# A change to a kernel

A Trainium2 kernel in raw Bass. Each change is traced through the code before it is run; then its result is given, and at the end why.

## The inputs

From the reference program:

~~~python
kernel_name = 'mk_gnn_ffn_d1_gnn_r8_d2da37'
~~~

The reference program's inputs, by name, type and shape:

~~~text
x: float32 [6250, 256]
src: int32 [200000]
dst: int32 [200000]
L0_gnn_W1: float32 [256, 256]
L0_gnn_b1: float32 [256]
L0_gnn_W2: float32 [256, 256]
L0_gnn_b2: float32 [256]
L0_gnn_W3: float32 [256, 256]
L0_gnn_b3: float32 [256]
L0_ffn_attention_mask: float32 [8, 1, 1, 512]
L0_ffn_wr: float32 [256, 1]
L0_ffn_br: float32 [1]
L0_ffn_w1: float32 [256, 1024]
L0_ffn_b1: float32 [1024]
L0_ffn_w2: float32 [1024, 256]
L0_ffn_b2: float32 [256]
~~~

## The kernel

This version passes the check below. Parts that the changes do not touch are left out, as marked.

~~~python
from contextlib import ExitStack
import math
import numpy as np
import concourse.bass as bass
from concourse import mybir
ALU = mybir.AluOpType
ACT = mybir.ActivationFunctionType
AX = mybir.AxisListType
F32 = mybir.dt.float32
F16 = mybir.dt.float16
I32 = mybir.dt.int32
RED = bass.bass_isa.ReduceOp
P = 128
D = 256
HALVES = D // P
N = 6250
TILES = -(-N // P)
NP = TILES * P
LAST = N - (TILES - 1) * P
E = 200000
EJ = 13
ET = P * EJ
# ... lines 23 to 29 stand in the diff
DWIN = TD * P // W
# ... lines 31 to 36 stand in the diff
    reach = [math.sqrt(min(d, N) / N) for d in (BASE[w], BASE[w] + WIDTH[w])]
    n = E * (reach[1] - reach[0])
    return math.ceil((n + MARGIN * math.sqrt(n)) / P)
QUOTA = [quota(w) for w in range(WN)]
DSTEPS = sum(QUOTA[:SPARSE0])
CHD = -(-DSTEPS // P)
SSTEPS = sum(QUOTA[SPARSE0:])
CHS = -(-SSTEPS // P)
# ... lines 45 to 48 left out
SFIRST = [sum(QUOTA[SPARSE0:SPARSE0 + i]) for i in range(TS + 1)]
# ... lines 50 to 58 left out
RUNS = runs_of(0, DWIN) + runs_of(SPARSE0, WN)
# ... lines 60 to 67 left out
BWIN = 16
EVACS = DWIN // W
PER_TILE = P // BWIN
ASLOTS = 3
# ... lines 72 to 77 stand in the diff
PAIRS = TILES // PAIR_TILES
BLK = 448
HID = 4 * D
HM = HID // P
# ... lines 82 to 108 stand in the diff
SPARSE_STEP = {q: sum(QUOTA[SPARSE0 + Q[p] - TD] for p in SPARSE_Q if p < q) for q in SPARSE_Q}
TILE_PAIR = [FIRST[P // W * n] // 2 for n in range(TD)] + [NPAIR]
# ... lines 111 to 121 left out
    return due
DUE = due_units()
# ... lines 124 to 130 stand in the diff
    for i, u in enumerate(table):
        out.setdefault(u, []).append(i)
# ... lines 133 to 142 stand in the diff
EXTRA_INS = by_unit(EXTRA_IN_AT)
FETCHES = by_unit(FETCH_AT)
# ... lines 145 to 147 left out
TABLES = 14 + 2 * len(RUNS)
def build(nc, x, dst_rows, edges, gw, gb, wr, br, w1, b1, w2, b2, out):
    ctx = ExitStack()
    with ctx:
# ... lines 152 to 161 left out
        small, smalli = sb("small", [P, 24]), sb("smalli", [P, 8], I32)
# ... lines 163 to 167 left out
def graph(nc, ctx, space, ones, route, small, smalli, b1_sb, br_b, x, dst_rows, edges, gw, gb, wr, br, b1, b2, turned_xn):
    def sb(name, shape, dt=F32):
        return ctx.enter_context(nc.sbuf_tensor(name, shape, dt))
    def sem(name):
        return ctx.enter_context(nc.semaphore(name))
    def dram(name, shape, dt=F32):
        return nc.dram_tensor(name, shape, dt, kind="Internal").ap()
    area_a, area_b, area_r, area_t, area_g, area_w = (space[n][:] for n in ("a", "b", "ring", "tables", "rows", "work"))
    adj = dram("adj", (TD, P, TILES * P), F16)
    lo_dram = dram("lo_dram", (WCOLS, P))
    tab_dram = dram("tab_dram", (WN, 3))
    deg_dram = dram("deg_dram", (NP, 1))
# ... lines 180 to 187 stand in the diff
    at = 5 * SBASE // 2
    high16 = area_a[:, at:at + SSTEPS * 8].bitcast(F16).rearrange("p (s n) -> p s n", n=16)
# ... lines 190 to 197 left out
    found_rows = area_g[:, 0:WCOLS * P].rearrange("p (k e) -> p k e", k=WCOLS)
    lo_row = area_g[:, WCOLS * P:WCOLS * P + WN + 1]
# ... lines 200 to 208 stand in the diff
    at = SBASE + SBASE // 2
    ohi = area_t[:, at:at + RING * WC].bitcast(F16).rearrange("p (r i n) -> p r i n", r=RING, i=2)
    olo = area_t[:, at + RING * WC:at + RING * (WC + P)].bitcast(F16).rearrange("p (r n i) -> p r n i", r=RING, i=2)
    at = TILES * P // 2
    xn = area_t[:, at:at + KC * D].rearrange("p (i d) -> p i d", i=KC)
# ... lines 214 to 220 stand in the diff
    ep = area_w[:, 0:2 * D].rearrange("p (i d) -> p i d", i=2)
    u_sb = area_w[:, 2 * D:4 * D].rearrange("p (i d) -> p i d", i=2)
    xt = area_w[:, 2 * D:4 * D].rearrange("p (i d) -> p i d", i=2)
    fresh = area_w[:, 4 * D:6 * D].rearrange("p (i f n) -> p i f n", i=2, f=HALVES)
    x_again = area_w[:, 4 * D:6 * D].rearrange("p (i d) -> p i d", i=2)
    nodes = area_b.rearrange("p (t d) -> p t d", t=TILES)
    hh = [a.bitcast(F16).rearrange("p (t d) -> p t d", t=TILES) for a in (area_a, area_b, area_a)]
    hots_area = sb("hots", [P, HOTS, P], F16)
    hots_f = hots_area[:].rearrange("p s n -> p (s n)").bitcast(F32)
    turned, zeros = hots_f[:, 0:D], hots_f[:, 2 * D:3 * D]
    junk = [hots_f[:, i:i + P].bitcast(F16) for i in (D, D + P, 5 * D, 5 * D + P)]
    absw = hots_f[:, 3 * D:5 * D].rearrange("p (k n) -> p k n", k=HALVES)
    key_s, src_s = sb("key_s", [P, CHS * P]), sb("src_s", [P, CHS * P], I32)
    gw_sb, gb_sb = sb("gw_sb", [P, 3, HALVES, D]), sb("gb_sb", [P, 3, HALVES])
    ident, ident16, ones16 = sb("ident", [P, P]), sb("ident16", [P, P], F16), sb("ones16", [P, P], F16)
    zeros16 = sb("zeros16", [P, P], F16)
    iota16, iota_two, iota_four = sb("iota16", [P, WC], F16), sb("iota_two", [P, P, 2], F16), sb("iota_four", [P, P], F16)
# ... lines 238 to 244 left out
    first_j, per_tile = sb("first_j", [P, EJ]), sb("per_tile", [P, EJ])
    before, running = sb("before", [1, P]), sb("running", [P, P])
# ... lines 247 to 252 left out
    part_f = sb("part_f", [P, 1])
    degw, degs, by_tile = sb("degw", [P, (WCOLS - 1) * W]), sb("degs", [16, TS * 8]), sb("by_tile", [TILES, P])
# ... lines 255 to 261 stand in the diff
        "p_carry", "p_tiles", "p_steps", "p_order", "p_colsum", "low_out", "table_out"))
    row_in = [sem(f"row_in{k}") for k in range(WCOLS)]
    pair_in = [sem(f"pair_in{c}") for c in range(CH)]
    x_in = [sem(f"x_in{g}") for g in range(GROUPS)]
# ... lines 266 to 272 stand in the diff
        "more_step", "more_in", "more_hot", "more_sum", "more_out", "over", "passed"))
    (agg_d, spot, g_used, part_sum, summed, turned_s, relued, product_s, hi_s, lo_s) = (sem(n) for n in (
        "dense_sum", "spot", "gathered_used", "part_sum", "summed", "tile_turned", "relued", "product", "high", "low"))
    a_stored = [sem(f"a_stored{i}") for i in range(ASLOTS)]
    a_in = [sem(f"a_in{i}") for i in range(ASLOTS + 1)]
    g_in = [sem(f"g_in{i}") for i in range(GR)]
    e_in = [sem(f"e_in{i}") for i in range(2)]
    e_scaled = sem("extra_scaled")
    rows_out = [sem(f"rows_out{l}") for l in range(3)]
    xa_in = [sem(f"xa_in{i}") for i in range(2)]
    (m_v, m_p, stat_s, root_s, norm_s, xt_t, xt_o) = (sem(n) for n in (
        "m_max", "m_all", "stat_step", "root", "xn_ready", "xn_turned", "xt_out"))
    x_added, xt_st = sem("x_added"), [sem(f"xt_stored{i}") for i in range(2)]
# ... lines 286 to 293 stand in the diff
    colsum = pw[1][:, 0, 0:D]
# ... lines 295 to 309 stand in the diff
            def done(ins, name=None):
                steps["all"] += 1
                if name:
                    steps[name] = steps["all"]
                ins.then_inc(c_dve, 1)
                dve.wait_ge(c_dve, steps["all"])
# ... lines 316 to 321 left out
            done(dve.memset(zeros16[:], 0.0))
# ... lines 323 to 329 stand in the diff
            dve.wait_ge(c_init, 2)
            done(dve.tensor_copy(ident16[:], ident[:]))
            done(dve.memset(before[:, 0:1], -1.0))
            dve.wait_ge(p_carry, 1)
            done(dve.tensor_tensor_scan(before[:, 1:P], by_rows[0:1, 0:P - 1], ident[0:1, 1:P], -1.0, ALU.max, ALU.max), "before")
            dve.wait_ge(p_carry, 2)
# ... lines 336 to 342 stand in the diff
            group_scale(1)
            falls = larger[:].rearrange("p j w -> p (j w)").bitcast(F32)[:, 0:ET - 1]
# ... lines 345 to 347 left out
            done(dve.tensor_tensor(order, order, carry, ALU.max), "order")
# ... lines 349 to 408 left out
            def turned_picks():
                for i, (c, k) in enumerate(DSPANS):
                    done(dve.tensor_scalar(span_base[:, i:i + 1], step_base[:, c:c + 1], float(-W * P * k), None, ALU.add))
                    done(dve.tensor_scalar(turned_pick[:, i, :], iota_four[:], span_base[:, i:i + 1], None, ALU.is_equal),
# ... lines 413 to 419 stand in the diff
                done(dve.tensor_tensor(excess_row[0:1], excess_row[0:1], quota_row[0:1], ALU.subtract))
# ... lines 421 to 429 left out
                done(dve.tensor_scalar(rounds_f[:, 1:2], rounds_f[:, 1:2], 1.0, None, ALU.add))
                done(dve.tensor_scalar(rounds_f[:, 0:1], rounds_f[:, 0:1], 1.0, None, ALU.max))
# ... lines 432 to 438 stand in the diff
                done(dve.tensor_reduce(small[:, 2:3], colsum, AX.X, ALU.max), "bound squared")
                done(dve.scalar_tensor_tensor(absw, gw_sb[:, 1], -1.0, gw_sb[:, 1], ALU.mult, ALU.max), "magnitudes 1")
# ... lines 441 to 458 left out
            def sum_tile(q):
# ... lines 460 to 472 left out
                dve.scalar_tensor_tensor(tile, bank(q)[:, 0:D], f, ep[:, q % 2], ALU.mult, ALU.add).then_inc(part_sum, 1)
                dve.wait_ge(part_sum, q + 1)
                dve.scalar_tensor_tensor(tile, bank(q)[:, D:2 * D], f, tile, ALU.mult, ALU.add).then_inc(summed, 1)
            def low_tile(q):
                l, t = q // TILES + 1, Q[q]
# ... lines 478 to 493 stand in the diff
                dve.tensor_reduce(small[:, 18:19], peaks, AX.X, ALU.max).then_inc(m_v, 1)
                dve.wait_ge(m_p, 1)
# ... lines 496 to 545 left out
            def upto(limit):
                for u in range(at["u"] + 1, limit + 1):
                    for q in SUMS.get(u, ()):
                        sum_tile(q)
                        if q >= 2 * TILES:
                            add_x(q)
                            if q % KC == KC - 1:
                                norm_group((q - 2 * TILES) // KC)
                    for q in LOWS.get(u, ()):
# ... lines 555 to 562 stand in the diff
            done(dve.tensor_tensor(absw, gw_sb[:, 0], gw_sb[:, 0], ALU.mult), "squares")
# ... lines 564 to 607 left out
            while j < NPAIR:
                one_hots(j)
# ... lines 610 to 616 stand in the diff
                n = len(BATCHES[b])
# ... lines 618 to 620 left out
                for i in range(n):
                    pe.transpose(ag[0][:, i * P:i * P + P], key_f[:, i], ident[:])
                    mm = pe.transpose(ag[1][:, i * P:i * P + P], slo_f[:, i], ident[:])
                mm.then_inc(batch_t, 1)
            def turn_first(g):
# ... lines 626 to 628 left out
                for f in range(HALVES):
                    mm = pe.transpose(px[:, f * P:(f + 1) * P], nodes[:, g, f * P:(f + 1) * P], ident[:])
                mm.then_inc(l_t, 1)
            def product_first(g):
                pe.wait_ge(l_o, g + 1)
# ... lines 634 to 640 stand in the diff
            def first_products(until):
# ... lines 642 to 645 left out
            def step(s):
# ... lines 647 to 653 left out
                pe.matmul(pw[v % 2][:, h, half * WC:half * WC + WC], olo[:, j % RING, :, i], ohi[:, j % RING, i],
                          start=s == FIRST[w], stop=s == FIRST[w + 1] - 1, skip_group_check=True).then_inc(used, 1)
            def pair(j):
                for s in range(2 * j, min(2 * j + 2, DSTEPS)):
                    step(s)
# ... lines 659 to 687 stand in the diff
                    if i == 0:
                        pe.matmul(bank(q), ident16[:], hh[l][:, t, :], start=True, stop=False)
                    else:
                        g = SPARSE_STEP[q] + i - 1
                        pe.wait_ge(g_in[g % GR], 16 * (g // GR + 1))
                        pe.wait_ge(spot, g + 1)
# ... lines 694 to 700 stand in the diff
            def product(q):
                l = q // TILES + 1
                pe.wait_ge(relued, q + 1)
                pe.wait_ge(lo_s, q)
                for f in range(HALVES):
                    mm = pe.matmul(ph[:, 0:D], fresh[:, q % 2, f, :], gw_sb[:, l, f, :], start=f == 0, stop=f == HALVES - 1)
                mm.then_inc(product_s, 1)
            def turn_x(i):
                if i % KC == 0:
                    pe.wait_ge(norm_s, i // KC + 1)
# ... lines 711 to 717 stand in the diff
                with pe.Fori(0, again):
                    with pe.Fori(0, inner):
                        pe.reg_add(n, n, 1)
# ... lines 721 to 730 stand in the diff
                while at["u"] < limit:
# ... lines 732 to 755 left out
            for j in range(EJ):
                pe.wait_ge(c_dve, steps[f"larger {j}"])
                for k in range(WCOLS):
                    m = P if k < WCOLS - 1 else TS
                    mm = pe.matmul(counted[0:m, k:k + 1], larger[:, j, k * P:k * P + m], ones16[:, 0:1], start=False,
# ... lines 761 to 768 left out
            for c in range(CH):
                for n_done, (i, (e, k)) in enumerate((i, s) for i, s in enumerate(SPANS) if s[0] == c):
                    pe.matmul(of_steps[:, c, :], pick[:, i], low_thr[:, k, :], start=n_done == 0, stop=False,
                              skip_group_check=True)
                mm = pe.matmul(of_steps[:, c, :], offset_f[:, c * P:c * P + P], ident[0:1, 0:2], start=False, stop=True,
# ... lines 774 to 831 left out
        def _(act):
# ... lines 833 to 853 left out
            def put_first(t):
                act.wait_ge(l_t, t + 1)
                if t:
                    act.wait_ge(l_mm, t)
# ... lines 858 to 869 stand in the diff
                    act.wait_ge(agg_d, n - ASLOTS + 1)
                    act.wait_ge(a_stored[n % ASLOTS], 16 * (n // ASLOTS))
                act.wait_ge(used, FIRST[v * W + W])
# ... lines 873 to 887 left out
            def high(q):
                l, t = q // TILES + 1, Q[q]
                act.wait_ge(product_s, q + 1)
                act.activation(hh[l][:, t, 0:D], ph[:, 0:D], ACT.Copy, scale=factor[:, l, t:t + 1]).then_inc(hi_s, 1)
# ... lines 892 to 894 left out
            def xt_out(i):
# ... lines 896 to 902 stand in the diff
                    with act.Fori(0, inner):
                        act.reg_add(n, n, 1)
# ... lines 905 to 913 stand in the diff
                    for q in TURNS.get(u, ()):
                        relu(q)
                    for q in LOWS.get(u, ()):
                        if q == TILES:
                            act.wait_ge(c_dve, steps["factors 2"])
                        high(q)
                    if u in SPILL_AT:
                        spill(SPILL_AT.index(u))
                    for q in EXTRAS.get(u, ()):
                        extra_scaled(q)
                    for i in X_TURNS.get(u, ()):
                        xt_out(i)
                    for q in SUMS.get(u, ()):
                        if q >= 2 * TILES and q % KC == KC - 1:
                            root_x((q - 2 * TILES) // KC)
                at["u"] = max(at["u"], limit)
# ... lines 930 to 941 left out
            put_first(TILES - 1)
# ... lines 943 to 949 stand in the diff
            act.wait_ge(c_dve, steps["rounds"])
# ... lines 951 to 954 left out
            act.activation(dinv, ag[0][:, 0:TILES], ACT.Sqrt, bias=one_sb[:]).then_inc(rooted, 1)
# ... lines 956 to 967 stand in the diff
            pool.wait_ge(c_init, 1)
# ... lines 969 to 971 left out
            pool.iota(thr_f[:, 0:SPARSE0], pattern=[[W, SPARSE0]], base=0, channel_multiplier=0, **small_ok).then_inc(c_pool, 1)
# ... lines 973 to 983 left out
            for a, b in RUNS:
                q, s = QUOTA[a], slice(STEP_AT[a], STEP_AT[a] + QUOTA[a] * (b - a))
                pool.iota(base_i[:, s].rearrange("p (w i) -> p w i", i=q), pattern=[[WIDTH[a], b - a], [0, q]], base=BASE[a],
                          channel_multiplier=0).then_inc(c_pool, 1)
                pool.iota(offset_f[:, s].rearrange("p (w i) -> p w i", i=q), pattern=[[0, b - a], [P, q]], base=0,
                          channel_multiplier=0, **small_ok).then_inc(c_pool, 1)
            for a, b in ((DSTEPS, SBASE), (SBASE + SSTEPS, STEPS)):
                pool.iota(base_i[:, a:b], pattern=[[0, b - a]], base=-1, channel_multiplier=0).then_inc(c_pool, 1)
# ... lines 992 to 998 stand in the diff
                pool.indirect_dma_start(found_rows[0:m, k, :], None, dst_rows.rearrange("p (j e) -> (p j) e", e=P),
                                        bass.IndirectOffsetOnAxis(tile_i[0:m, k:k + 1], 0)).then_inc(row_in[k], 16)
            pool.wait_ge(c_dve, steps["edge of each step"])
            for b in BATCHES:
                for c in b:
                    pool.indirect_dma_start(gathered[:, c].rearrange("p e i -> p (e i)"), None, edges,
                                            bass.IndirectOffsetOnAxis(step_i[:, c:c + 1], 0)).then_inc(pair_in[c], 16)
# ... lines 1006 to 1014 stand in the diff
                pool.reg_add(m, m, 1)
                pool.wait_ge(more_step, pool.snap(m))
# ... lines 1017 to 1029 stand in the diff
                with pool.Fori(0, again):
                    each(pool.memset(which, 0.0))
                    with pool.Fori(0, inner):
                        pool.reg_add(n, n, 1)
                        each(pool.tensor_copy(which_i, which))
                        moved(pool.indirect_dma_start(item, None, tab_dram, bass.IndirectOffsetOnAxis(which_i, 0)))
                        each(pool.tensor_tensor(edge, item[:, 0:1], start_of, ALU.add))
                        each(pool.tensor_scalar(edge_i, edge, float(E), None, ALU.min))
                        moved(pool.indirect_dma_start(pair_i, None, edges, bass.IndirectOffsetOnAxis(edge_i, 0)))
                        each(pool.tensor_copy(node, pair_i[:, 0:1]))
                        each(pool.tensor_tensor(node, node, item[:, 1:2], ALU.subtract))
                        each(pool.tensor_scalar(bad, node, item[:, 2:3], 16384.0, ALU.is_ge, ALU.mult))
                        each(pool.tensor_tensor(node, node, bad, ALU.add))
                        each(pool.tensor_scalar(more_hot, iota16[:, 0:P], node, None, ALU.is_equal))
                        each(pool.tensor_tensor(base_of, item[:, 1:2], part_f[:], ALU.add))
                        each(pool.tensor_copy(target_i, base_of))
                        if l >= 0:
                            moved(pool.indirect_dma_start(more_rows, None, row_dram[l],
                                                          bass.IndirectOffsetOnAxis(pair_i[:, 1:2], 0)))
                        pool.sem_inc(more_ready, 1)
# ... lines 1050 to 1056 stand in the diff
                        if l >= 0:
                            each(pool.tensor_tensor(more_old, more_old, more_sums[:, D:2 * D], ALU.add))
                        moved(pool.indirect_dma_start(target, bass.IndirectOffsetOnAxis(target_i, 0),
                                                      more_old[:, 0:width], None))
# ... lines 1061 to 1091 stand in the diff
            sp.dma_start(nodes[:, 0:KC, :], x[0:KC * P, :].rearrange("(t p) d -> p t d", p=P)).then_inc(x_in[0], 16)
            sp.dma_start(gw_sb[:, 0], gw[0].rearrange("(k p) n -> p k n", p=P)).then_inc(first_in, 16)
# ... lines 1094 to 1114 left out
            with nc.allow_non_contiguous_dma(reason="a table of ranges"):
                for i, row in enumerate((lo_row[0:1, 0:WN], thr_f[0:1], quota_row[0:1])):
                    sp.dma_start(tab_dram[:, i:i + 1].rearrange("w o -> o w"), row).then_inc(tab_out, 16)
                sp.wait_ge(deg_copied, 2)
# ... lines 1119 to 1126 stand in the diff
            sp.dma_start(by_tile[:], deg_dram.rearrange("(t p) o -> t (p o)", p=P)).then_inc(deg_back, 16)
            for g in range(GROUPS):
# ... lines 1129 to 1136 stand in the diff
                if m == 0:
                    sp.wait_ge(used, DSTEPS)
                else:
                    sp.wait_ge(agg_d, TD + m - 4 + 1)
# ... lines 1141 to 1161 left out
            def store_rows(q):
                l, t = q // TILES + 1, Q[q]
                sp.wait_ge(lo_s, q + 1)
                sp.dma_start(row_dram[l][t * P:t * P + P, :], hh[l][:, t, :]).then_inc(rows_out[l], 16)
            def store_xt(i):
                t = Q[2 * TILES + i]
                sp.wait_ge(xt_o, i + 1)
# ... lines 1169 to 1175 stand in the diff
                    sp.wait_ge(used, DSTEPS)
                    with nc.allow_non_contiguous_dma(reason="small vectors"):
                        sp.dma_start(wr_b, wr.rearrange("d o -> o d").broadcast_to([P, D])).then_inc(later_in, 16)
                    sp.dma_start(b2_b, b2.rearrange("(o d) -> o d", o=1).broadcast_to([P, D])).then_inc(later_in, 16)
# ... lines 1180 to 1191 left out
def finish(nc, space, ones, route, small, smalli, turned_xn, br_b, w1, b1_sb, w2, out):
    with ExitStack() as ctx:
        def sem(name):
            return ctx.enter_context(nc.semaphore(name))
        tables, ring, spare = space["tables"][:], space["ring"][:], space["rows"][:]
        nodes = space["b"][:].rearrange("p (t d) -> p t d", t=TILES)
        w1_sb = tables[:, 0:HALVES * HID].rearrange("p (k n) -> p k n", k=HALVES)
        at = TILES * P // 2 + KC * D + D
# ... lines 1200 to 1202 left out
        xt = space["a"][:].rearrange("p (c f n) -> p c f n", c=PAIRS, f=HALVES)
        summed = space["work"][:, 0:2 * D].rearrange("p (i d) -> p i d", i=2)
        score, tie, col, ahead, chosen, gate, real, zeros, flags = (spare[:, i * 64:i * 64 + TILES] for i in range(9))
# ... lines 1206 to 1209 left out
        psz = [ctx.enter_context(nc.psum_tensor(f"fp{i}", [P, 512], F32)) for i in range(8)]
# ... lines 1211 to 1246 left out
                def done(ins, name=None):
                    steps["all"] += 1
                    if name:
                        steps[name] = steps["all"]
                    ins.then_inc(s_v, 1)
                    dve.wait_ge(s_v, steps["all"])
# ... lines 1253 to 1375 left out
~~~

## The check

Each version is built for the chip and then run in the instruction-level simulator with its race detector on. The run must end, and the outputs must be finite and agree with the reference within bounds. A version can fail by a data race, a semaphore race, a deadlock, NaN or inf, wrong values, a read of memory that it has not written, or a refusal by the build. The simulator fills memory that was never written with NaN and refuses most reads of bytes that still belong to an earlier tile.

## Change 1, to the kernel above

~~~diff
--- before.py
+++ after.py
@@ -23,7 +23,7 @@
 ETILES = -(-E // P)
 PAD = 8191
 MARGIN = 3.9
-TD = 31
+TD = 32
 TS = TILES - TD
 W = 4
 WC = W * TILES
@@ -31,6 +31,7 @@
 WCOLS = -(-DWIN // P) + 1
 SPARSE0 = (WCOLS - 1) * P
 WN = SPARSE0 + TS
+WP = WN + WN % 2
 BASE = [W * w for w in range(SPARSE0)] + [P * (TD + i) for i in range(TS)]
 WIDTH = [W] * DWIN + [0] * (SPARSE0 - DWIN) + [P] * TS
 def quota(w):
@@ -72,6 +73,7 @@
 GR = 16
 HOTS = 24
 LAG = 2
+AHEAD = 8
 KC = 7
 GROUPS = TILES // KC
 PAIR_TILES = 7
@@ -82,27 +84,41 @@
 KEEP = max(1, int(0.5 * N)) - 1
 EPS = 1e-5
 BN = 6
-def size(t):
-    return TILES + 1 if t < TD else 1 + QUOTA[SPARSE0 + t - TD]
-def order_of(layer):
-    order, i = [], 0
-    for n in range(TD):
-        while i < TS and (n >= 2 + 3 * i // 2 if layer == 0 else n >= int(2.5 + (i + 1) * (TD - 2.5) / TS)):
-            order.append(TD + i)
-            i += 1
-        order.append(n)
-    return order + list(range(TD + i, TILES))
-ORDERS = [order_of(l) for l in range(3)]
+SPARSE_FROM = (4 * TILES + 4, 230, 230)
+SPARSE_TO = TD * TILES - 30
+PAUSE = (9, 5, 5)
+def merged(layer):
+    dense = [(t, i) for t in range(TD) for i in range(TILES)]
+    sparse = []
+    for t in range(TD, TILES):
+        sparse += [(t, i) for i in range(1 + QUOTA[SPARSE0 + t - TD])] + [None] * PAUSE[layer]
+    sparse, n, out = sparse[:-PAUSE[layer]], 0, []
+    for d, u in enumerate(dense):
+        out.append(u)
+        while n < len(sparse) and (d + 1 - SPARSE_FROM[layer]) * len(sparse) >= (n + 1) * (SPARSE_TO - SPARSE_FROM[layer]):
+            out += [sparse[n]] if sparse[n] else []
+            n += 1
+    return out
+SEQUENCES = [merged(l) for l in range(3)]
+ORDERS = [sorted(range(TILES), key=lambda t: max(n for n, u in enumerate(s) if u[0] == t)) for s in SEQUENCES]
 Q = ORDERS[0] + ORDERS[1] + ORDERS[2]
-END = [sum(size(t) for t in Q[:i + 1]) for i in range(len(Q))]
-START = [END[i] - size(Q[i]) for i in range(len(Q))]
-UNITS = END[-1]
-UNIT = [(q, i) for q in range(len(Q)) for i in range(size(Q[q]))]
-SPILL_AT = [END[0] + 15, START[TILES] + 104, START[2 * TILES] + 104]
-SUM_AT = [max(END[q], SPILL_AT[q // TILES] + 23 + 14 * (q % TILES)) if q % TILES < 4 else END[q] for q in range(len(Q))]
+UNIT = [(l * TILES + ORDERS[l].index(t), i) for l, s in enumerate(SEQUENCES) for t, i in s]
+UNITS = len(UNIT)
+START = [min(u for u, (p, i) in enumerate(UNIT) if p == q) for q in range(len(Q))]
+END = [max(u for u, (p, i) in enumerate(UNIT) if p == q) + 1 for q in range(len(Q))]
+SPILL_AT = [END[0], START[TILES] + 185, START[2 * TILES] + 185]
+OVER_AT = [SPILL_AT[0] + 45, SPILL_AT[1] + 70, SPILL_AT[2] + 70]
+def sum_units():
+    out = []
+    for q in range(len(Q)):
+        u = max(END[q], OVER_AT[q // TILES] + 16)
+        out.append(max(u, out[-1] + 15) if q % TILES else u)
+    return out
+SUM_AT = sum_units()
 TURN_AT = [u + 12 for u in SUM_AT]
 PROD_AT = [u + 26 for u in SUM_AT]
-EXTRA_AT = [max(START[q], SPILL_AT[q // TILES]) for q in range(len(Q))]
+EXTRA_IN_AT = [OVER_AT[q // TILES] if q % TILES < 2 else SUM_AT[q - 2] + 1 for q in range(len(Q))]
+EXTRA_AT = [min(max(EXTRA_IN_AT[q] + 10, SUM_AT[q] - 12), SUM_AT[q]) for q in range(len(Q))]
 DENSE_Q = [q for q in range(len(Q)) if Q[q] < TD]
 SPARSE_Q = [q for q in range(len(Q)) if Q[q] >= TD]
 DENSE_NO = {q: d for d, q in enumerate(DENSE_Q)}
@@ -124,7 +140,6 @@
 EARLY_PAIRS = 6
 DINV_PAIR = 46
 MEASURE_AT = PROD_AT[TILES - 1] + 1
-EXTRA_IN_AT = [SPILL_AT[q // TILES] if q % TILES < 2 else SUM_AT[q - 2] + 1 for q in range(len(Q))]
 FETCH_AT = [DUE[-1]] + [END[DENSE_Q[TD + m - 4]] for m in range(1, 2 * TD)]
 def by_unit(table):
     out = {}
@@ -133,10 +148,24 @@
     return out
 SUMS = by_unit(SUM_AT)
 LOWS = by_unit(PROD_AT[:2 * TILES])
-SPOTS = {max(START[SPARSE_Q[0]] - 40, 0): [SPARSE_Q[0]]}
-for p, q in zip(SPARSE_Q, SPARSE_Q[1:]):
-    SPOTS.setdefault(max(START[q] - 40, END[p]), []).append(q)
-TURN_X_AT = [END[2 * TILES + i // KC * KC + KC - 1] + 50 + 4 * (i % KC) for i in range(TILES)]
+STEP_UNIT = [u for u, (q, i) in enumerate(UNIT) if Q[q] >= TD and i]
+STEP_TILE = [SFIRST[Q[q] - TD] + i - 1 for q, i in UNIT if Q[q] >= TD and i]
+SPOTS = by_unit([u - 60 for u in STEP_UNIT])
+TURN_X_AT = [SUM_AT[2 * TILES + i // KC * KC + KC - 1] + 85 + 5 * (i % KC) for i in range(TILES)]
+def bank_table():
+    banks, before, last, d = [], [], {}, 0
+    for q in sorted(range(len(Q)), key=START.__getitem__):
+        if Q[q] >= TD:
+            b = 2
+        elif q < TILES:
+            b = 2 if Q[q] == 2 else (Q[q] + (Q[q] > 2)) % 2
+        else:
+            b, d = (3, 4, 5, 0, 1)[d % 5], d + 1
+        banks.append((q, b))
+        before.append((q, last.get(b, -1)))
+        last[b] = q
+    return dict(banks), dict(before)
+BANK, BANK_BEFORE = bank_table()
 TURNS = by_unit(TURN_AT[:2 * TILES])
 EXTRAS = by_unit(EXTRA_AT)
 X_TURNS = by_unit(TURN_X_AT)
@@ -180,8 +209,8 @@
     extra = [dram(f"extra{l}", (NP, D)) for l in range(3)]
     row_dram = [dram(f"row_dram{l}", (NP, 2 * D), F16) for l in range(3)]
     rows = area_a[:, 0:ET]
-    larger = area_a[:, ET:ET + EJ * WN // 2].bitcast(F16).rearrange("p (j w) -> p j w", j=EJ)
-    at = ET + EJ * WN // 2
+    larger = area_a[:, ET:ET + EJ * WP // 2].bitcast(F16).rearrange("p (j w) -> p j w", j=EJ)
+    at = ET + EJ * WP // 2
     base_i = area_a[:, at:at + STEPS].bitcast(I32)
     thr_f = area_a[:, at + STEPS:at + STEPS + WN]
     ge = area_a[:, 0:5 * SBASE // 2].bitcast(F16).rearrange("p (r s) -> p r s", r=5)
@@ -200,9 +229,18 @@
     quota_row = area_g[:, WCOLS * P + WN + 1:WCOLS * P + 2 * WN + 1]
     excess_row = area_t[:, STEPS + 2 * D:STEPS + 2 * D + WN]
     slots = [area_g[:, i * D:i * D + D].bitcast(F16) for i in range(GR)]
-    more_rows, more_old = area_g[:, 0:D].bitcast(F16), area_g[:, D:2 * D]
-    more_sums, more_hot = area_g[:, 2 * D:4 * D], area_g[:, 4 * D:4 * D + P // 2].bitcast(F16)
-    more, more_i = area_g[:, 5 * D:5 * D + 16], area_g[:, 5 * D + 16:5 * D + 24].bitcast(I32)
+    def more_area(l):
+        return area_g if l < 1 else area_t[:, TILES * P // 2:]
+    def rows_of(l):
+        return more_area(l)[:, 0:D].bitcast(F16)
+    def old_of(l):
+        return more_area(l)[:, D:2 * D]
+    def sums_of(l):
+        return more_area(l)[:, 2 * D:4 * D]
+    def spot_of(l):
+        return more_area(l)[:, 4 * D:4 * D + P // 2].bitcast(F16)
+    def items_of(l):
+        return more_area(l)[:, 5 * D:5 * D + 16], more_area(l)[:, 5 * D + 16:5 * D + 24].bitcast(I32)
     offset_f, bias_rows = area_t[0:1, 0:STEPS], area_t[:, STEPS:STEPS + 2 * D].rearrange("p (l d) -> p l d", l=2)
     key = area_t[:, 0:SBASE]
     slo = area_t[:, SBASE:SBASE + SBASE // 2].bitcast(F16)
@@ -214,7 +252,7 @@
     wr_b, b2_b, b3_b = (area_t[:, at + KC * D + i * D:at + KC * D + i * D + D] for i in range(3))
     tiles16 = [area_r[:, i * at:i * at + at].bitcast(F16).rearrange("p (k d) -> p k d", k=TILES) for i in range(ASLOTS)]
     tiles16.append(area_t[:, 0:at].bitcast(F16).rearrange("p (k d) -> p k d", k=TILES))
-    SLOT_OF = (3, 1, 2, 0)
+    SLOT_OF = (3,) + tuple((TD - 4 + m) % ASLOTS for m in range(1, 4))
     hi_i = area_w[:, 0:2 * D].bitcast(I32).rearrange("p (c e) -> p c e", c=BATCH)
     key_f = area_w[:, 2 * D:4 * D].rearrange("p (c e) -> p c e", c=BATCH)
     slo_f = area_w[:, 4 * D:6 * D].rearrange("p (c e) -> p c e", c=BATCH)
@@ -255,7 +293,7 @@
     rounds_f, rounds_i = sb("rounds_f", [1, 4]), sb("rounds_i", [1, 2], I32)
     eps_sb, one_sb = sb("eps", [P, 1]), sb("one", [P, 1])
     carry, order = small[:, 0:1], small[:, 1:2]
-    thr16 = area_w[:, 0:WN // 2].bitcast(F16)
+    thr16 = area_w[:, 0:WP // 2].bitcast(F16)
     (c_init, c_pool, c_dve, first_in, weights_in, later_in, rows_in) = (sem(n) for n in (
         "c_init", "c_pool", "c_dve", "first_weights_in", "weights_in", "later_in", "rows_in"))
     (p_carry, p_tiles, p_steps, p_order, p_sum, low_out, tab_out) = (sem(n) for n in (
@@ -266,7 +304,8 @@
     (batch_t, counted_s, deg_ready, deg_copied, deg_out, deg_in, deg_back, deg_turned, rooted) = (sem(n) for n in (
         "batch_turned", "steps_counted", "degrees_ready", "degrees_copied", "degrees_out", "degrees_in", "degrees_back",
         "degrees_turned", "rooted"))
-    (hot, used, evac, stored_s) = (sem(n) for n in ("hot", "used", "evac", "zeros_stored"))
+    (hot, used, evac, looped, stored_0, stored_s) = (sem(n) for n in (
+        "hot", "used", "evac", "loops_added", "zeros_stored_first", "zeros_stored"))
     (moment, l_rec, l_n, l_t, l_o, l_mm, l_h, hi_1, lo_1) = (sem(n) for n in (
         "moment", "l_reciprocal", "l_normed", "l_turned", "l_stationary", "l_product", "l_h", "high_first", "low_first"))
     (more_step, more_in, more_ready, more_sum, more_out, over, passed) = (sem(n) for n in (
@@ -286,8 +325,11 @@
     def ps(name, shape):
         return ctx.enter_context(nc.psum_tensor(name, shape, F32))
     pw = [ps(f"pw{i}", [P, 2, 512]) for i in range(2)]
-    ag = [ps(f"ag{i}", [P, 512]) for i in range(2)]
-    px, ph = ps("px", [P, 512]), ps("ph", [P, 512])
+    ag = [ps(f"ag{i}", [P, 512]) for i in range(3)]
+    both = ps("both", [P, 2 * D])
+    px, ph = both[:, 0:D], both[:, D:2 * D]
+    ph_first, px_again = ag[2][:, 0:D], pw[1][:, 1, 0:D]
+    spilled = [both[:], pw[1][:, 1, :], pw[1][:, 1, :]]
     by_rows = pw[0][:, 0, :]
     counted = pw[0][:, 1, 0:WCOLS]
     of_steps = pw[0][:, 1, 64:64 + 2 * CH].rearrange("p (c i) -> p c i", i=2)
@@ -295,15 +337,7 @@
     disorder = pw[1][:, 1, 0:1]
     steps = {"all": 0}
     def bank(q):
-        if q < TILES:
-            return ag[q % 2][:]
-        return (pw[0][:, 0, :], pw[0][:, 1, :], ag[0][:], ag[1][:])[(q - TILES) % 4]
-    def bank_free(q):
-        if q < TILES:
-            return q - 1
-        return max(q - 3, TILES if q - TILES in (2, 3) else 0)
-    def sums_before(q):
-        return sum(1 for d in DENSE_Q if d < q)
+        return (ag[0][:], ag[1][:], ag[2][:], pw[0][:, 0, :], pw[0][:, 1, :], pw[1][:, 0, :])[BANK[q]]
     with nc.Block() as block:
         @block.vector
         def _(dve):
@@ -323,7 +357,7 @@
             done(dve.memset(zeros, 0.0), "zeros")
             done(dve.memset(ones16[:], 1.0), "ones")
             dve.wait_ge(c_pool, 2)
-            done(dve.tensor_copy(thr16, thr_f))
+            done(dve.tensor_copy(thr16[:, 0:WN], thr_f))
             dve.wait_ge(rows_in, 16)
             done(dve.tensor_reduce(per_tile[:], rows.rearrange("p (j e) -> p j e", j=EJ), AX.X, ALU.max))
             done(dve.tensor_tensor_scan(first_j[:], per_tile[:], per_tile[:], -1.0, ALU.max, ALU.max), "row ends")
@@ -336,7 +370,7 @@
             done(dve.tensor_copy(carry, by_rows[:, P:P + 1]))
             done(dve.tensor_scalar(per_tile[:], first_j[:], carry, None, ALU.max))
             for j in range(EJ):
-                done(dve.tensor_scalar(larger[:, j, :], thr16, per_tile[:, j:j + 1], None, ALU.is_gt), f"larger {j}")
+                done(dve.tensor_scalar(larger[:, j, 0:WN], thr16[:, 0:WN], per_tile[:, j:j + 1], None, ALU.is_gt), f"larger {j}")
             dve.wait_ge(p_tiles, 1)
             done(dve.tensor_copy(tile_i[:], counted), "tile of each window")
             group_scale(0)
@@ -413,7 +447,7 @@
                          "turned picks")
             def count_rounds():
                 dve.wait_ge(low_out, 32)
-                dve.wait_ge(c_pool, TABLES + len(RUNS) + 1)
+                dve.wait_ge(c_pool, TABLES + len(RUNS) + (DWIN < SPARSE0))
                 lo, following = lo_row[0:1, 0:WN], lo_row[0:1, 1:WN + 1]
                 done(dve.memset(lo_row[0:1, WN:WN + 1], float(E)))
                 done(dve.tensor_tensor(excess_row[0:1], following, lo, ALU.subtract))
@@ -432,7 +466,8 @@
                 done(dve.tensor_copy(rounds_i[:], rounds_f[:, 0:2]))
                 done(dve.tensor_tensor(lo, lo, quota_row[0:1], ALU.add))
                 done(dve.memset(quota_row[0:1, 0:DWIN], float(W)))
-                done(dve.memset(quota_row[0:1, DWIN:SPARSE0], 0.0))
+                if DWIN < SPARSE0:
+                    done(dve.memset(quota_row[0:1, DWIN:SPARSE0], 0.0))
                 done(dve.memset(quota_row[0:1, SPARSE0:WN], float(P)), "rounds")
             def bounds():
                 dve.wait_ge(p_sum, 1)
@@ -478,16 +513,15 @@
                 dve.wait_ge(hi_s, q + 1)
                 dve.scalar_tensor_tensor(hh[l][:, t, D:2 * D], ph[:, 0:D], factor[:, l, t:t + 1], hh[l][:, t, 0:D],
                                          ALU.mult, ALU.subtract).then_inc(lo_s, 1)
-            def spots(q):
-                t = Q[q]
-                if q == SPARSE_Q[0]:
-                    dve.wait_ge(stored_s, 48)
-                for i in range(QUOTA[SPARSE0 + t - TD]):
-                    g, s = SPARSE_STEP[q] + i, SFIRST[t - TD] + i
-                    if g >= HOTS:
-                        dve.wait_ge(g_used, g - HOTS + 1)
-                    dve.tensor_scalar(hots_area[:, g % HOTS, :], iota16[:, 0:P], key_s[:, s:s + 1], None,
-                                      ALU.is_equal).then_inc(spot, 1)
+            def spot_step(g):
+                if g == 0:
+                    dve.wait_ge(stored_0, 16)
+                    dve.wait_ge(stored_s, 32)
+                if g >= HOTS:
+                    dve.wait_ge(g_used, g - HOTS + 1)
+                s = STEP_TILE[g]
+                dve.tensor_scalar(hots_area[:, g % HOTS, :], iota16[:, 0:P], key_s[:, s:s + 1], None,
+                                  ALU.is_equal).then_inc(spot, 1)
             def measure():
                 dve.wait_ge(lo_s, TILES)
                 done(dve.tensor_reduce(peaks, hh[1][:, :, 0:D], AX.X, ALU.max, apply_absolute_value=True))
@@ -555,8 +589,8 @@
                         low_tile(q)
                     if u == MEASURE_AT:
                         measure()
-                    for q in SPOTS.get(u, ()):
-                        spots(q)
+                    for g in SPOTS.get(u, ()):
+                        spot_step(g)
                 at["u"] = max(at["u"], limit)
             group_scale(2)
             dve.wait_ge(first_in, 16)
@@ -610,7 +644,7 @@
                 if j >= LAG:
                     upto(DUE[j - LAG])
                 j += 1
-            upto(UNITS)
+            upto(UNITS + 300)
         @block.tensor
         def _(pe):
             def turn_batch(b):
@@ -634,7 +668,7 @@
                 if g:
                     pe.wait_ge(l_h, g)
                 for f in range(HALVES):
-                    mm = pe.matmul(ph[:, 0:D], turned[:, f * P:(f + 1) * P], gw_sb[:, 0, f, :], start=f == 0,
+                    mm = pe.matmul(ph_first, turned[:, f * P:(f + 1) * P], gw_sb[:, 0, f, :], start=f == 0,
                                    stop=f == HALVES - 1)
                 mm.then_inc(l_mm, 1)
             first = {"g": 0}
@@ -659,29 +693,25 @@
             def unit(u):
                 q, i = UNIT[u]
                 l, t = q // TILES, Q[q]
-                if i == 0 and bank_free(q) > 0:
-                    pe.wait_ge(summed, bank_free(q))
+                if i == 0 and BANK_BEFORE[q] >= 0:
+                    pe.wait_ge(summed, BANK_BEFORE[q] + 1)
                 if t < TD:
                     if i == 0:
                         if l == 0:
-                            pe.wait_ge(evac, PER_TILE * (t + 1))
+                            pe.wait_ge(looped, t + 1)
                         else:
                             m = DENSE_NO[q] - TD
                             pe.wait_ge(a_in[SLOT_OF[m % 4]], 16 * (m // 4 + 1))
                     a = tiles16[t % ASLOTS if l == 0 else SLOT_OF[(DENSE_NO[q] - TD) % 4]]
                     first_of_layer = q % TILES == 0
-                    if i == TILES:
-                        k, weights = t, ident16[:]
-                    else:
-                        k = ORDERS[l - 1][i] if l and first_of_layer else i
-                        weights = a[:, k, :]
-                    if first_of_layer and i < TILES:
+                    k = ORDERS[l - 1][i] if l and first_of_layer else i
+                    if first_of_layer:
                         if l == 0:
                             pe.wait_ge(lo_1, k + 1)
                         else:
                             pe.wait_ge(lo_s, (l - 1) * TILES + i + 1)
-                    mm = pe.matmul(bank(q), weights, hh[l][:, k, :], start=i == 0, stop=i == TILES)
-                    if i == TILES:
+                    mm = pe.matmul(bank(q), a[:, k, :], hh[l][:, k, :], start=i == 0, stop=i == TILES - 1)
+                    if i == TILES - 1:
                         mm.then_inc(agg_d, 1)
                 else:
                     n = QUOTA[SPARSE0 + t - TD]
@@ -694,7 +724,7 @@
                         pe.matmul(bank(q), hots_area[:, g % HOTS, :], slots[g % GR], start=False, stop=i == n).then_inc(g_used, 1)
             def turn_tile(q):
                 pe.wait_ge(summed, q + 1)
-                pe.wait_ge(relued, q)
+                pe.wait_ge(lo_s, q)
                 for f in range(HALVES):
                     mm = pe.transpose(px[:, f * P:(f + 1) * P], u_sb[:, q % 2, f * P:(f + 1) * P], ident[:])
                 mm.then_inc(turned_s, 1)
@@ -711,7 +741,7 @@
                 if i >= 2:
                     pe.wait_ge(xt_o, i - 1)
                 for f in range(HALVES):
-                    mm = pe.transpose((px, ph)[i % 2][:, f * P:(f + 1) * P], xn[:, i % KC, f * P:(f + 1) * P], ident[:])
+                    mm = pe.transpose((px, px_again)[i % 2][:, f * P:(f + 1) * P], xn[:, i % KC, f * P:(f + 1) * P], ident[:])
                 mm.then_inc(xt_t, 1)
             again, inner, n = (pe.alloc_register(r) for r in ("rounds_left", "windows_left", "windows_summed"))
             def spill(l):
@@ -721,10 +751,10 @@
                         pe.wait_ge(more_ready, pe.snap(n))
                         pe.sem_inc(passed, 1)
                         if l < 0:
-                            mm = pe.matmul(ag[0][:, 300:301], more_hot, ones16[:, 0:1], start=True, stop=True,
+                            mm = pe.matmul(ag[0][:, 300:301], spot_of(l), ones16[:, 0:1], start=True, stop=True,
                                            skip_group_check=True)
                         else:
-                            mm = pe.matmul(ph[:], more_hot, more_rows, start=True, stop=True, skip_group_check=True)
+                            mm = pe.matmul(spilled[l], spot_of(l), rows_of(l), start=True, stop=True, skip_group_check=True)
                         mm.then_inc(more_sum, 1)
             at = {"u": 0, "turn": 0, "product": 0, "x": 0}
             def units(limit):
@@ -858,12 +888,9 @@
                 act.activation(turned, px[:, 0:D], ACT.Copy).then_inc(l_o, 1)
             def out_first(t):
                 act.wait_ge(l_mm, t + 1)
-                act.activation(nodes[:, t], ph[:, 0:D], ACT.Copy).then_inc(l_h, 1)
+                act.activation(nodes[:, t], ph_first, ACT.Copy).then_inc(l_h, 1)
             def high_first(t):
                 act.activation(hh[0][:, t, 0:D], nodes[:, t], ACT.Copy, scale=factor[:, 0, t:t + 1]).then_inc(hi_1, 1)
-            def zero_extra(l):
-                act.dma_start(extra[l].rearrange("(t p) d -> p t d", p=P),
-                              zeros.unsqueeze(1).broadcast_to([P, TILES, D])).then_inc(stored_s, 16)
             def evac_group(v):
                 n = v // PER_TILE
                 if v % PER_TILE == 0 and n >= ASLOTS:
@@ -896,7 +923,7 @@
                 act.wait_ge(xt_t, i + 1)
                 if i >= 2:
                     act.wait_ge(xt_st[i % 2], 16 * (i // 2))
-                act.activation(xt[:, i % 2], (px, ph)[i % 2][:, 0:D], ACT.Copy).then_inc(xt_o, 1)
+                act.activation(xt[:, i % 2], (px, px_again)[i % 2][:, 0:D], ACT.Copy).then_inc(xt_o, 1)
             again, inner, n = (act.alloc_register(r) for r in ("rounds_left", "windows_left", "windows_summed"))
             def spill(l):
                 with act.Fori(0, again):
@@ -905,9 +932,9 @@
                         act.wait_ge(more_sum, act.snap(n))
                         act.sem_inc(passed, 1)
                         if l < 0:
-                            act.activation(more_sums[:, 0:1], ag[0][:, 300:301], ACT.Copy).then_inc(more_out, 1)
+                            act.activation(sums_of(l)[:, 0:1], ag[0][:, 300:301], ACT.Copy).then_inc(more_out, 1)
                         else:
-                            act.activation(more_sums, ph[:], ACT.Copy).then_inc(more_out, 1)
+                            act.activation(sums_of(l), spilled[l], ACT.Copy).then_inc(more_out, 1)
             at = {"u": -1}
             def upto(limit):
                 for u in range(at["u"] + 1, limit + 1):
@@ -943,7 +970,8 @@
             out_first(TILES - 1)
             act.wait_ge(c_dve, steps["bound squared"])
             act.activation(small[:, 7:8], small[:, 2:3], ACT.Sqrt, scale=D * 1.01 ** 2).then_inc(rooted, 1)
-            zero_extra(0)
+            act.dma_start(extra[0].rearrange("(t p) d -> p t d", p=P),
+                          zeros.unsqueeze(1).broadcast_to([P, TILES, D])).then_inc(stored_0, 16)
             act.wait_ge(deg_ready, 1)
             act.activation(degw[:], ag[1][:, 0:(WCOLS - 1) * W], ACT.Copy).then_inc(deg_copied, 1)
             act.activation(degs[:], ag[1][0:16, 64:64 + TS * 8], ACT.Copy).then_inc(deg_copied, 1)
@@ -956,12 +984,10 @@
             act.wait_ge(c_dve, steps["factors 0"])
             for t in range(TILES):
                 high_first(t)
-            zero_extra(1)
-            zero_extra(2)
             for v in range(EVACS):
                 upto(DUE[(FIRST[v * W + W] - 1) // 2 - 1])
                 evac_group(v)
-            upto(UNITS + 200)
+            upto(UNITS + 300)
         @block.gpsimd
         def _(pool):
             pool.memset(ident[:], 0.0).then_inc(c_init, 1)
@@ -992,7 +1018,8 @@
                 pool.iota(offset_f[:, a:b], pattern=[[0, b - a]], base=0, channel_multiplier=0, **small_ok).then_inc(c_pool, 1)
             for a, b in RUNS:
                 pool.memset(quota_row[0:1, a:b], float(P * QUOTA[a])).then_inc(c_pool, 1)
-            pool.memset(quota_row[0:1, DWIN:SPARSE0], 1.0e6).then_inc(c_pool, 1)
+            if DWIN < SPARSE0:
+                pool.memset(quota_row[0:1, DWIN:SPARSE0], 1.0e6).then_inc(c_pool, 1)
             pool.wait_ge(c_dve, steps["tile of each window"])
             for k in range(WCOLS):
                 m = P if k < WCOLS - 1 else TS
@@ -1006,9 +1033,8 @@
             pool.wait_ge(c_dve, steps["rounds"])
             again, inner, n, m = (pool.alloc_register(r) for r in (
                 "rounds_left", "windows_left", "windows_fetched", "steps_done"))
-            fetched = pool.alloc_register("rows_fetched")
             pool.reg_load([again, inner], rounds_i[0:1, 0:2])
-            for r in (n, m, fetched):
+            for r in (n, m):
                 pool.reg_mov(r, 0)
             def each(ins):
                 ins.then_inc(more_step, 1)
@@ -1017,13 +1043,15 @@
                 pool.sem_inc(passed, 1)
             def moved(ins):
                 ins.then_inc(more_in, 16)
-                pool.reg_add(fetched, fetched, 16)
-                pool.wait_ge(more_in, pool.snap(fetched))
+                pool.wait_ge(more_in, 16)
+                pool.inc_swdge_sem([more_in], [16], mode="sub")
                 pool.sem_inc(passed, 1)
-            start_of, which, edge, node, base_of, bad = (more[:, i:i + 1] for i in range(6))
-            item = more[:, 8:11]
-            which_i, edge_i, pair_i, target_i = more_i[:, 0:1], more_i[:, 1:2], more_i[:, 2:4], more_i[:, 4:5]
             def spill(l):
+                more, more_i = items_of(l)
+                more_rows, more_old, more_sums, more_hot = rows_of(l), old_of(l), sums_of(l), spot_of(l)
+                start_of, which, edge, node, base_of, bad = (more[:, i:i + 1] for i in range(6))
+                item = more[:, 8:11]
+                which_i, edge_i, pair_i, target_i = more_i[:, 0:1], more_i[:, 1:2], more_i[:, 2:4], more_i[:, 4:5]
                 width = 1 if l < 0 else D
                 target = deg_dram if l < 0 else extra[l]
                 each(pool.tensor_copy(start_of, part_f[:]))
@@ -1050,7 +1078,7 @@
                         pool.wait_ge(more_out, pool.snap(n))
                         pool.sem_inc(passed, 1)
                         if l < 0:
-                            pool.wait_ge(deg_out, 48)
+                            pool.wait_ge(deg_out, 48 if DWIN % P else 32)
                         moved(pool.indirect_dma_start(more_old[:, 0:width], None, target,
                                                       bass.IndirectOffsetOnAxis(target_i, 0)))
                         each(pool.tensor_tensor(more_old[:, 0:width], more_old[:, 0:width], more_sums[:, 0:width], ALU.add))
@@ -1061,31 +1089,43 @@
                         each(pool.tensor_scalar(which, which, 1.0, None, ALU.add))
                     each(pool.tensor_scalar(start_of, start_of, float(P), None, ALU.add))
                 pool.sem_inc(over, 1)
-            def fetch_rows(q):
-                l, t = q // TILES, Q[q]
-                for i in range(QUOTA[SPARSE0 + t - TD]):
-                    g, s = SPARSE_STEP[q] + i, SFIRST[t - TD] + i
-                    if g >= GR:
-                        pool.wait_ge(g_used, g - GR + 1)
-                    pool.indirect_dma_start(slots[g % GR], None, row_dram[l],
-                                            bass.IndirectOffsetOnAxis(src_s[:, s:s + 1], 0)).then_inc(g_in[g % GR], 16)
+            def fetch_row(g):
+                if g >= GR:
+                    pool.wait_ge(g_used, g - GR + 1)
+                s = STEP_TILE[g]
+                pool.indirect_dma_start(slots[g % GR], None, row_dram[g // SSTEPS],
+                                        bass.IndirectOffsetOnAxis(src_s[:, s:s + 1], 0)).then_inc(g_in[g % GR], 16)
+            def add_loops(n):
+                pool.wait_ge(evac, PER_TILE * (n + 1))
+                a = tiles16[n % ASLOTS][:, n, :]
+                pool.tensor_tensor(a, a, ident16[:], ALU.add).then_inc(looped, 1)
             pool.wait_ge(tab_out, 48)
             spill(-1)
+            add_loops(0)
             pool.wait_ge(rows_out[0], 16 * GROUPS)
-            pool.wait_ge(stored_s, 48)
+            pool.wait_ge(stored_0, 16)
             spill(0)
-            for q in SPARSE_Q[:TS]:
-                fetch_rows(q)
-            pool.wait_ge(rows_out[1], 16 * TILES)
-            spill(1)
-            pool.wait_ge(m_v, 1)
-            pool.partition_all_reduce(small[:, 19:20], small[:, 18:19], P, RED.max).then_inc(m_p, 1)
-            for q in SPARSE_Q[TS:2 * TS]:
-                fetch_rows(q)
-            pool.wait_ge(rows_out[2], 16 * TILES)
-            spill(2)
-            for q in SPARSE_Q[2 * TS:]:
-                fetch_rows(q)
+            n_looped = 1
+            for g in range(SSTEPS):
+                while n_looped < TD and START[DENSE_Q[n_looped]] <= (STEP_UNIT[g - GR] + 40 if g >= GR else START[DENSE_Q[1]]):
+                    add_loops(n_looped)
+                    n_looped += 1
+                fetch_row(g)
+            while n_looped < TD:
+                add_loops(n_looped)
+                n_looped += 1
+            for l in range(1, 3):
+                pool.wait_ge(rows_out[l], 16 * TILES)
+                for g in range(l * SSTEPS, l * SSTEPS + AHEAD):
+                    fetch_row(g)
+                if l == 1:
+                    pool.wait_ge(stored_s, 32)
+                spill(l)
+                if l == 1:
+                    pool.wait_ge(m_v, 1)
+                    pool.partition_all_reduce(small[:, 19:20], small[:, 18:19], P, RED.max).then_inc(m_p, 1)
+                for g in range(l * SSTEPS + AHEAD, (l + 1) * SSTEPS):
+                    fetch_row(g)
         @block.sync
         def _(sp):
             sp.dma_start(rows, dst_rows).then_inc(rows_in, 16)
@@ -1119,8 +1159,9 @@
                 whole = DWIN // P
                 sp.dma_start(deg_dram[0:whole * P * W].rearrange("(k p r) o -> p k (r o)", p=P, r=W),
                              degw[:, 0:whole * W].rearrange("p (k r) -> p k r", r=W)).then_inc(deg_out, 16)
-                sp.dma_start(deg_dram[whole * P * W:TD * P].rearrange("(p r) o -> p (r o)", r=W),
-                             degw[0:DWIN - whole * P, whole * W:whole * W + W]).then_inc(deg_out, 16)
+                if DWIN > whole * P:
+                    sp.dma_start(deg_dram[whole * P * W:TD * P].rearrange("(p r) o -> p (r o)", r=W),
+                                 degw[0:DWIN - whole * P, whole * W:whole * W + W]).then_inc(deg_out, 16)
                 sp.dma_start(deg_dram[TD * P:NP].rearrange("(t h l) o -> h t (l o)", h=16, l=8),
                              degs[:].rearrange("h (t l) -> h t l", l=8)).then_inc(deg_out, 16)
             sp.wait_ge(over, 1)
@@ -1129,8 +1170,11 @@
                 sp.wait_ge(lo_1, g * KC + KC)
                 sp.dma_start(row_dram[0][g * KC * P:(g + 1) * KC * P, :].rearrange("(t p) d -> p t d", p=P),
                              hh[0][:, g * KC:(g + 1) * KC, :]).then_inc(rows_out[0], 16)
+            for l in range(1, 3):
+                sp.dma_start(extra[l].rearrange("(t p) d -> p t d", p=P),
+                             zeros.unsqueeze(1).broadcast_to([P, TILES, D])).then_inc(stored_s, 16)
             def store_tile(n):
-                sp.wait_ge(evac, PER_TILE * (n + 1))
+                sp.wait_ge(looped, n + 1)
                 sp.dma_start(adj[n], tiles16[n % ASLOTS].rearrange("p k d -> p (k d)")).then_inc(a_stored[n % ASLOTS], 16)
             def fetch_tile(m):
                 n = m % TD
@@ -1169,7 +1213,7 @@
                 c, at = t // PAIR_TILES, t % PAIR_TILES * P
                 sp.dma_start(turned_xn[c, :, :, at:at + P], xt[:, i % 2].rearrange("p (f n) -> p f n", f=HALVES)).then_inc(
                     xt_st[i % 2], 16)
-            for u in range(UNITS + 200):
+            for u in range(UNITS + 300):
                 for n in STORES.get(u, ()):
                     store_tile(n)
                 if u == FETCH_AT[0]:
~~~

### Trace

1. Hunks in order.
- Constants: TD 31→32; WP, AHEAD, PAUSE are new.
- Schedule: `merged` interleaves sparse and dense units; SUM_AT, SPILL_AT, OVER_AT, EXTRA_AT, SPOTS, BANK and BANK_BEFORE are rebuilt.
- `larger` and `thr16` are padded to WP; spill scratch becomes `more_area(l)`; SLOT_OF changes.
- Semaphores: looped and stored_0 are new, and stored_s falls to 32.
- PSUM: `ag` has 3 banks, px and ph share `both`, and spills use `spilled[l]`.
- DVE: `spot_step(g)` works per step. PE: the self-loop matmul goes and turn_tile waits lo_s.
- Act: the zero stores of extra 1 and 2 move to SP. Pool: `moved` subtracts, `add_loops` and AHEAD prefetch are new. SP: stores wait `looped`.

2. Sizes. TILES=49, TS=17, DWIN=4096/4=1024, WCOLS=9, SPARSE0=1024, WN=1041, WP=1042. Is an odd WN a bitcast fault? `larger[:, j, 0:WN]` writes 1041 of 1042 columns. PE's last slice is 1024 to 1041, so the pad column is not read there.

3. DWIN == SPARSE0 empties three things. The Pool memset is skipped, and DVE's wait loses one through `(DWIN < SPARSE0)`. The second degree DMA is skipped, leaving two increments, and Pool waits `48 if DWIN % P else 32` = 32. The counts match.

4. PSUM banks: pw 4, ag 3, both 1, which is 8. Can PE write px while DVE reads ph in the same bank, which the Trainium skill says collides? `turn_tile` now waits `lo_s, q`, so the low of q-1, the last ph reader, is complete. `product(q)` waits `relued, q + 1`, so Act has left px. This closes.

5. Self loops. Pool waits `evac, PER_TILE * (n + 1)` and adds ident16 in SBUF. PE waits `looped, t + 1` and SP's store waits `looped, n + 1`. PE's removed evac wait is implied. The f16 operands lie in SBUF, which Pool may access.

6. Zero stores. SP's two DMAs bring stored_s to 32. `spot_step(0)` waits for stored_0 16 and stored_s 32, so the later spot steps overwrite `zeros` in the hots area only after both. Pool's spill(1) waits 32. Ordered.

7. Step numbering. QUOTA of tile 32: n = 200000·(0.822095−0.809543) ≈ 2510, so (2510+195)/128 = 21.1 → 22. The 17 quotas sum to about 330. Sparse tiles are emitted and end in ascending t, so g from STEP_UNIT and SPARSE_STEP agree.

8. Measure against Pool. DVE's `measure` waits m_p, which Pool issues only after spill(1). Is that a cycle? PE reaches its spill at START+185 using banks 3, 4, 5 and 0. Bank 0 needs the sum of layer 0's last dense tile, at about START+0, before MEASURE_AT at about START+27. No cycle there.

9. Layer 0 into layer 1. Layer 0's last sums fall near 1861, 1885 and 1915, so PROD_AT is at most 1941. Layer 1's tile 0 waits lo_s 49 at unit 1915+48. Satisfied.

10. Layer 1, units relative to its start. SPILL_AT=185, OVER_AT=255, so the first sum is at max(49, 271)=271. `max(u, out[-1] + 15)` then gives 286, 301, 316, 331, 346 for dense tiles 1 to 5, which end by 314. Tile 5 reuses bank 3 and starts near 249, waiting on the sum at 271. DVE has no low between 249 and 271 (first PROD_AT is 297), so this wait is met.

11. First sparse tile of layer 1. The list has 347+16·5=427 entries over 1538−230=1308 dense units, so entry n comes at d+1 ≥ 230+3.063(n+1). Tile 32 takes n=0..22; n=22 comes at d+1=301, so its END is 301+23=324. Six dense tiles end earlier, so it is local q 6 and SUM_AT = max(324, 346+15) = 361.

12. Next sparse tile, 33. Five pauses skip n=23..27; n=28 comes at d+1=319, so START = 319+23 = 342. It uses bank 2 again, and BANK_BEFORE is local q 6. PE issues `pe.wait_ge(summed, BANK_BEFORE[q] + 1)` at unit 342, while DVE sums q 6 at unit 361.

13. Can DVE reach 361 while PE stands at 342? Local q 4 has SUM_AT 331, TURN_AT 343 and PROD_AT 357. DVE's `LOWS` runs low_tile of q 4 at 357, before the sum at 361. It waits `hi_s, q + 1`. Act's `high` waits `product_s, q + 1`. PE's product of q 4 needs relued, which needs PE's turn of q 4. By the tables, both PE instructions stand at 343 and 357, behind the blocked unit 342.

14. Does a line let PE issue them earlier? PE's loop, `while at["u"] < limit:` with its "turn" and "product" counters, has its body left out. Act's and DVE's printed loops follow TURN_AT and PROD_AT by unit. If PE follows the same tables, PE waits for DVE's sum of q 6, DVE for Act's high of q 4, and Act for PE's product of q 4. Every edge is in program order, so timing does not help. One unit of slack either way in step 11 leaves 342 below 357.

15. Is layer 0 alike? There entries come every 2.725 dense units with 9 pauses. Tile 32 ends near 285 and tile 33 starts near 313, after the backlog from 110 has cleared. That layer runs through. In layer 2 there are no lows, but the same bank wait exists.

16. Other places. `moved` waits 16 then subtracts 16, with one DMA outstanding each time, so the value is 0 before the next. Spill scratch for layers 1 and 2 begins at area_t's `TILES * P // 2`, past tiles16[3]; it lets rows be prefetched into area_g's slots during the spill.

17. Weighing. No certain race or unwritten read shows in the printed lines. The bank-2 reuse in layer 1, during the backlog of sums after the late spill, makes a cycle on every schedule if PE issues by unit number. The forecast is a deadlock; the unseen body of PE's loop is what could undo it.

Verdict before the run: it deadlocks (chance of passing: 30 in 100).

### Result

The version deadlocked.

~~~text
DeadlockException: Deadlock detected!
simulate(): machine quiescent with 9 timeline(s) still parked — deadlock:
  Core 0: PE waits for DVE, DVE waits for ACT, ACT waits for PE.
  The program has branches, so an instruction said to be still to come may never run.
  Core 0: PE is stuck at I-16886 (Matmult, kernel.py:719): summed (Sem185) is 55 and must be >= 56. DVE I-6169 (TensorScalarPtr, kernel.py:510) would add 1, but comes 4 instructions after I-6161, where DVE is stuck; 91 more instructions would add to it.
  Core 0: DVE is stuck at I-6161 (TensorScalarPtr, kernel.py:514): high (Sem189) is 53 and must be >= 54. ACT I-24010 (Activation, kernel.py:918) would add 1, but comes 4 instructions after I-24004, where ACT is stuck; 44 more instructions would add to it.
  Core 0: ACT is stuck at I-24004 (EventSemaphore, just before kernel.py:913): tile_turned (Sem186) is 53 and must be >= 54. PE I-16890 (Matmult, kernel.py:729) would add 1, but comes 3 instructions after I-16886, where PE is stuck; 44 more instructions would add to it.
  Core 0: SP is stuck at I-29779 (DMACopy, kernel.py:1198): part_sum (Sem184) is 55 and must be >= 56. DVE I-6167 (TensorScalarPtr, kernel.py:508) would add 1, but comes 3 instructions after I-6161, where DVE is stuck; 91 more instructions would add to it.
  Core 0: PL is stuck at I-26772 (RegisterMove, just befo
~~~

## Trying a fix

Steps 12 to 14 found it: PE's wait for `summed` 56 is `BANK_BEFORE` 55 at unit 342, DVE's `high` 54 is the low of q 53 at 357, and ACT's `tile_turned` 54 is its turn at 343. Sparse tiles 32 and 33 need a later start.

~~~diff
--- before.py
+++ after.py
@@ -85,5 +85,5 @@
 EPS = 1e-5
 BN = 6
-SPARSE_FROM = (4 * TILES + 4, 230, 230)
+SPARSE_FROM = (4 * TILES + 4, 260, 260)
 SPARSE_TO = TD * TILES - 30
 PAUSE = (9, 5, 5)
~~~

With 1278 dense units for 427 entries, tile 32 ends at unit 352 and keeps its sum at 361, while tile 33 starts near 370. The turn at 343 and product at 357 then precede the wait. Later sparse starts follow an end by at least 17 units, against a sum delay below 15. Layer 2 gets the same room. The layer's end stays put. The risk is a later fault the deadlock hid, in layer 2 or its x turns. Chance of passing: 73 in 100.

The patched version passed the check.

The run confirms that the later start opens the cycle, and the check found no second fault behind it; the patched version was not run on a chip. It cures the fault by reordering: no wait is dropped. It gives up 30 dense units of interleaving at the front of layers 1 and 2. Layer 2 has no lows at these units, and no run tested its value alone. No printed assertion guards the bank table against a later shift.

## Why change 1 failed

The rule: a wait on a bank's previous user is safe only if that user's sum, with all that stands before it on DVE, depends on nothing that PE issues after the wait. It comes from code and message, since each engine's program order closes the cycle. The Trainium skill's page on debugging hangs lists unsatisfiable semaphore waits as a cause, so a chip would hang too (not run).

Before the change, PE ran tile after tile, and `bank_free` let layers 1 and 2 rotate four banks over sparse and dense tiles alike.

The trace in hindsight. The forecast was right. Steps 12 and 13 decided it.

Step 14 is false in one link, "Act for PE's product of q 4": ACT is parked earlier, on the transpose that PE holds at 343. Step 13 had named that transpose as a need.

Steps 13 and 14 rested on PE's left-out loop body. The message settles that doubt, since I-16890 comes after I-16886. Recounting gives the same 301, 324, 342, 361 and 427. No second fault showed once the patched version ran.

To carry over. When a software schedule places bank reuse, sums and later stages by unit number, check each reuse: the previous user's sum, and everything ahead of that sum on its engine, must depend only on work that the reusing engine issues before the reuse.
